# A change to a kernel

A Trainium2 kernel in raw Bass. Each change is traced through the code before it is run; then its result is given, and at the end why.

## The inputs

From the reference program:

~~~python
kernel_name = 'mk_xattn_ffn_d1_seqx_r2_1de055'
~~~

The reference program's inputs, by name, type and shape:

~~~text
x: float32 [2, 1024, 2048]
pos_BxS: int32 [2, 1024]
ctx_1024: float32 [2, 2048, 512]
L0_xattn_attn_read_w: float32 [512, 3, 4]
L0_xattn_attn_read_g: float32 [1536]
L0_xattn_attn_read_b: float32 [1536]
L0_xattn_qkv_w: float32 [3, 512, 512]
L0_xattn_attn_wod_w: float32 [520, 512]
L0_xattn_attn_wab_w: float32 [112, 512]
L0_xattn_attn_wab_b: float32 [112]
L0_xattn_attn_du_w: float32 [512, 8]
L0_xattn_attn_du_b: float32 [512]
L0_xattn_mlp_read_w: float32 [512, 2, 4]
L0_xattn_mlp_read_g: float32 [1024]
L0_xattn_mlp_read_b: float32 [1024]
L0_xattn_mlp_wod_w: float32 [520, 2048]
L0_xattn_mlp_wab_w: float32 [112, 2048]
L0_xattn_mlp_wab_b: float32 [112]
L0_xattn_mlp_du_w: float32 [512, 8]
L0_xattn_mlp_du_b: float32 [512]
L0_ffn_weight_q: int32 [2048, 2048]
L0_ffn_scale: float32 [2048, 32]
L0_ffn_zp: float32 [2048, 32]
L0_ffn_bias: float32 [2048]
~~~

## The kernel

This version passes the check below. Parts that the changes do not touch are left out, as marked.

~~~python
import math
from contextlib import ExitStack
import numpy as np
import concourse.bass as bass
from concourse import mybir
F32 = mybir.dt.float32
F32R = mybir.dt.float32r
I32 = mybir.dt.int32
BF16 = mybir.dt.bfloat16
ALU = mybir.AluOpType
ACT = mybir.ActivationFunctionType
AX = mybir.AxisListType.X
ds = bass.ds
P = 128
B, L, D = 2, 1024, 2048
T = B * L
H, C = 512, 4
RH = 16
HS = H // RH
DR = 8
NH, HD = 16, 32
M = 2048
NA = (C - 1) * RH
NAB = NA + C * RH
NW = H + DR + NAB
G = 64
EPS = 1e-5
TILES = T // P
KD, KH, KM = D // P, H // P, M // P
QT = L // P
HEADS = B * NH
CH = 4
# ... lines 33 to 38 stand in the diff
        self.reg, self.off, self.tiles = reg, off, tiles
    def __sub__(self, n):
        return Step(self.reg, self.off - n, self.tiles)
    def exists(self):
        return self.reg is not None or self.off >= 0
    def at(self, per=1, extra=0):
        if self.reg is None:
            return per * self.off + extra
        return self.reg * per + (self.off * per + extra)
    def turn(self, ring, per, extra=0):
        if self.reg is None:
            return per * (self.off // ring) + extra
        return self.reg * (per // ring) + (self.off // ring * per + extra)
def steps(eng, tiles, depth, unroll, body, peel=0, start=0, after=None):
    head = -(-max(depth, peel) // unroll) * unroll
    turns = (tiles - head) // unroll
    for s in range(start, head):
        body(Step(None, s, tiles), s % unroll, lambda d, s=s: 0 <= s - d < tiles)
    if turns:
        with eng.Fori(0, turns) as i:
            base = i * unroll
            for j in range(unroll):
                body(Step(base, head + j, tiles), j, lambda d: True)
    for s in range(head + turns * unroll, tiles + depth):
        body(Step(None, s, tiles), s % unroll, lambda d, s=s: 0 <= s - d < tiles)
        if after is not None and s >= tiles:
            after(s - tiles)
def count(tile, per, event):
    if tile.reg is None and tile.off >= tile.tiles:
        return per * tile.tiles
    assert per * tile.off + event > 0
    return tile.at(per, event)
# ... lines 71 to 75 left out
TAKEN = []
def allocators(nc, ctx, tag=""):
    def sb(name, shape, dt=F32):
        return ctx.enter_context(nc.sbuf_tensor(tag + name, shape, dt))
    def ps(name, shape, dt=F32):
        return ctx.enter_context(nc.psum_tensor(tag + name, shape, dt))
    def sem(name):
        handle = nc.alloc_semaphore(name=tag + name)
        TAKEN.append(handle)
        return handle
    return sb, ps, sem
def shelf(nc, tag, start, end):
    at = start
    def put(name, shape, dt=F32):
        nonlocal at
        handle = nc.alloc_sbuf_tensor_at(tag + name, shape, dt, offset=at)
        at += -(-4 * math.prod(shape[1:]) // 32) * 32
        assert at <= end, (tag, name, at, end)
        return handle
    return put
# ... lines 96 to 98 left out
def spread(ap, *dims):
    return ap.broadcast_to(list(dims))
def build_constants(nc, ctx, io):
    sb, ps, sem = allocators(nc, ctx, "c_")
    k = {}
    k["ident"] = sb("ident", [P, P])
# ... lines 105 to 108 left out
        sb2, _, sem = allocators(nc, c, "c_")
# ... lines 110 to 134 left out
def build_qkv(nc, io, k, zone):
    HD2 = HD // 2
    with ExitStack() as ctx:
        _, _, sem = allocators(nc, ctx, "s1_")
        O = 3
        OW = O * HD
        sb = shelf(nc, "s1_", zone["keep"], zone["tables"])
# ... lines 142 to 144 left out
        sb = shelf(nc, "s1_", zone["tables"] + 4 * zone["slot"], zone["end"])
# ... lines 146 to 155 left out
        sb = shelf(nc, "s1_", zone["small"], zone["keep"])
# ... lines 157 to 163 left out
        inv = sb("q_inv", [P, HD2])
# ... lines 165 to 167 left out
        w_in, small_in, blk, dve_w, act_w, pe_w, d = (sem(n) for n in
# ... lines 169 to 275 left out
        sb = shelf(nc, "s1_", zone["tables"], zone["tables"] + 4 * zone["slot"])
# ... lines 277 to 295 left out
        sb = shelf(nc, "s1_", zone["raw"], zone["end"])
# ... lines 297 to 595 left out
        return dict(sync=sync, tensor=tensor, scalar=scalar, gpsimd=gpsimd, vector=vector, rows_read=rows_read, stored=stored,
                    state_stored=state_stored, projected=projected, reads_out=reads_out, banks_out=banks_out,
                    outputs_out=outputs_out, values_made=values_made, added=added)
def build_attention(nc, io, k, zone, qkv):
    with ExitStack() as ctx:
        _, _, sem = allocators(nc, ctx, "s2_")
# ... lines 602 to 615 left out
        sb = shelf(nc, "s2_", zone["tables"], zone["end"])
# ... lines 617 to 622 left out
        sb = shelf(nc, "s2_", zone["small"], zone["keep"])
# ... lines 624 to 643 left out
        av_mm, o_ok = sem("av_mm"), sem("o_ok")
        o_out = [sem(f"o_out{i}") for i in range(2)]
        LAST = 4
# ... lines 647 to 655 left out
        def sync_ahead(sp, i):
# ... lines 657 to 687 left out
        def tensor(pe):
            def scores(s, p, g):
# ... lines 690 to 700 left out
                for qi, off in rows[g]:
                    at, kk = off, 0
                    while kk < (qi + 1) * P:
                        n = min((qi + 1) * P - kk, 512 - at % 512)
                        last = kk + n == (qi + 1) * P
# ... lines 706 to 778 left out
        def vector_ahead(dve, i):
            if i == 1:
                for g in range(SG - 1):
                    maxima(dve, Step(None, 0, HEADS), 0, g)
# ... lines 783 to 882 left out
        def outputs_out(pe):
            pe.wait_ge(o_ok, 2 * HEADS)
        return dict(sync_ahead=sync_ahead, sync=sync, vector_ahead=vector_ahead, tensor=tensor, scalar=scalar, gpsimd_ahead=gpsimd_ahead, gpsimd=gpsimd, vector=vector, stored=stored, values_read=values_read,
                    tables_read=tables_read, scores_out=scores_out, outputs_out=outputs_out)
def build_write1(nc, io, k, zone, qkv, att):
    HW = H // 2
    S0 = DR + 1
# ... lines 890 to 893 left out
    with ExitStack() as ctx:
        _, _, sem = allocators(nc, ctx, "s3_")
        sb = shelf(nc, "s3_", zone["keep"], zone["tables"])
        wh = sb("w_wh", [P, KH, NW], F32R)
# ... lines 898 to 918 stand in the diff
        m32 = sb("w_m32", [P, HD])
        flat64 = sb("w_flat", [P, P])
        wraw0 = shelf(nc, "s3_", zone["raw"] + 20 * 1024, zone["end"])("w_raw0", [P, 2, NW])
        wraw1 = shelf(nc, "s3_", zone["raw"] + 8 * 1024, zone["end"])("w_raw1", [P, 2, NW])
        braw = shelf(nc, "s3_", zone["raw"] + 13 * 1024 + 256, zone["end"])("w_braw", [P, NW])
        sb = shelf(nc, "s3_", zone["XB"], zone["XA"])
# ... lines 925 to 927 left out
        sb = shelf(nc, "s3_", zone["E"], zone["end"])
# ... lines 929 to 931 left out
        yn = sb("w_yn", [P, 2, H])
# ... lines 933 to 939 stand in the diff
        psA, psB, psD, psX, psT0, psT1, psR = banks(
# ... lines 941 to 951 stand in the diff
            if i == 2:
                qkv["projected"](sp)
                qkv["added"](sp, TILES)
                sp.sem_inc(k["settled"], 1)
# ... lines 956 to 973 stand in the diff
            dve.tensor_reduce(m32[:], k["ident"][:].rearrange("p (c j) -> p j c", c=C), AX, ALU.max)\
# ... lines 975 to 980 stand in the diff
            pool.memset(spf[:, 0:HD], 0.0).then_inc(ready, 1)
            pool.wait_ge(prep, 2)
            pool.sem_inc(k["settled"], 1)
            pool.wait_ge(rw_in, 16)
            pool.tensor_tensor(spf[:, HD:].rearrange("p (t j) -> p t j", j=HD),
                               spread(rw[:].rearrange("p t o -> p (t o)").unsqueeze(2), P, KD * 2, HD),
                               spread(m32[:].unsqueeze(1), P, KD * 2, HD), ALU.mult).then_inc(ready, 1)
            for part, raw in enumerate((wraw0, wraw1)):
                pool.wait_ge(w_hi, part + 1)
                pool.tensor_tensor(wl[:, 2 * part:2 * part + 2], raw[:], wh[:, 2 * part:2 * part + 2], ALU.subtract)\
                    .then_inc(w_lo, 1)
            pool.wait_ge(w_hi, 3)
# ... lines 993 to 999 stand in the diff
            return io[name][b * HEADS // B:(b + 1) * HEADS // B].rearrange(folded, j=width)
        def load_sums(sp, b):
            att["stored"](sp, (b + 1) * HEADS // B)
# ... lines 1003 to 1006 left out
        def store_inverse(sp, b):
            sp.wait_ge(rec_ok, b + 1)
# ... lines 1009 to 1015 stand in the diff
        ab_mm, pa_ok = sem("ab_mm"), sem("pa_ok")
        dl_mm, dl_ok, d_mm = sem("dl_mm"), sem("dl_ok"), sem("d_mm")
        low_e, relu_ok, sg_ok, den_ok, inv_ok, gate_ok = (sem(n) for n in
            ("low_e", "relu_ok", "sg_ok", "den_ok", "inv_ok", "gate_ok"))
        g_ok, t_ok = sem("g_ok"), sem("t_ok")
        sp_e, delta_ok, ab_ok, bar_ok = sem("sp_e"), sem("delta_ok"), sem("ab_ok"), sem("bar_ok")
        prod_ok, res_ok = sem("prod_ok"), sem("res_ok")
        t_mm, t_ev, r_mm = sem("t_mm"), sem("t_ev"), sem("r_mm")
        n_e, ln_e, yn_ok = sem("n_e"), sem("ln_e"), sem("yn_ok")
        g_mm, g_ev = sem("g_mm"), sem("g_ev")
        st_out = [sem(f"st_out{p}") for p in range(2)]
        t_out = [sem(f"t_out{p}") for p in range(2)]
# ... lines 1028 to 1039 left out
        LAST = 4
# ... lines 1041 to 1049 left out
        def load_state(sp, s, q):
            if (s - 3).exists():
                sp.wait_ge(t_ok, count(s - 3, C, C))
            sp.sem_inc(k["settled"], 1)
            if (s - 3).exists():
                sp.wait_ge(res_ok, count(s - 3, C, SKIP))
            sp.sem_inc(k["settled"], 1)
            sp.dma_start(hin[:, q], io["hsD"][ds((s - 1).at(P), P), :]).then_inc(h_in[q], 16)
        def sync_ahead(sp, i):
# ... lines 1059 to 1062 left out
            if i == 2:
                att["values_read"](sp)
                load_outputs(sp, Step(None, 0, TILES), 0)
                load_inverse(sp, 0)
                att["tables_read"](sp)
# ... lines 1068 to 1075 stand in the diff
                if s.reg is None and s.off == 2:
                    load_sums(sp, 1)
                if s.reg is None and s.off == 3:
                    store_inverse(sp, 1)
                if s.reg is None and s.off == 4:
# ... lines 1081 to 1085 left out
                if live(3):
                    sp.wait_ge(res_ok, count(s - 3, C, C))
                    sp.sem_inc(k["settled"], 1)
                    sp.dma_start(io["hs2"][ds((s - 3).at(P), P), :], res[:, q]).then_inc(st_out[q], 16)
# ... lines 1090 to 1097 left out
        def tensor(pe, after):
# ... lines 1099 to 1116 left out
            def product(s, side, live):
# ... lines 1118 to 1120 left out
                elif live(3):
                    pe.wait_ge(t_ev, count(s - 3, 4, 3))
                elif (s - 2).exists():
                    pe.wait_ge(pa_ok, count(s - 2, 2, 2))
# ... lines 1125 to 1127 left out
                for kt in range(KH):
                    for a, b in ((yh, wh), (yh, wl), (yl, wh)):
                        mm = pe.matmul(bank[:, 0:n], a[:, kt], b[:, kt, cols], start=False,
                                       stop=(kt == KH - 1 and a is yl))
                mm.then_inc(ab_mm, 1)
# ... lines 1133 to 1149 stand in the diff
                    pe.wait_ge(dl_ok, count(s - 1, 1, 1))
                if live(3):
                    pe.wait_ge(t_ev, count(s - 3, 4, (4, 2)[o]))
# ... lines 1153 to 1156 left out
                mm.then_inc(g_mm, 1)
            def deltas(s):
                pe.wait_ge(dl_ok, count(s - 1, 1, 1))
                if (s - 2).exists():
                    pe.wait_ge(res_ok, count(s - 2, C, FIRST + 1))
                pe.matmul(psD[:], dlT[:], du[:], start=True, stop=True).then_inc(d_mm, 1)
            def read(s):
                pe.wait_ge(t_ev, count(s - 3, 4, 4))
# ... lines 1165 to 1171 left out
                                       spf[:, HD + kt * 2 * HD - lead:HD + (kt + 1) * 2 * HD],
                                       start=True, stop=True)
# ... lines 1174 to 1187 stand in the diff
                    turn(s, q, 2)
                if live(1):
                    product(s, 0, live)
                if live(3):
# ... lines 1192 to 1201 stand in the diff
                if live(1):
# ... lines 1203 to 1208 stand in the diff
                act.wait_ge(ab_ok, count(s - 2, 1, 1))
                if c == 0:
                    if (s - 3).exists():
                        act.wait_ge(res_ok, count(s - 3, C, C))
                else:
                    act.wait_ge(res_ok, count(s - 2, C, SKIP if c == 1 else FIRST))
                act.activation((psX, psD, psX)[c][:], ab[:, c], ACT.Exp, scale=-1.0).then_inc(bar_ok, 1)
            def evacuate(s, j):
                act.wait_ge(t_mm, count(s - 3, 4, j + 1))
                if j == 0 and (s - 4).exists():
                    act.wait_ge(r_mm, count(s - 4, 1, 1))
                bank = (psT[0], psT[1], psB, psT[0])[j]
                act.activation(hT[:, 4 * j:4 * j + 4].rearrange("p t j -> p (t j)"), bank[:], ACT.Copy)\
                   .then_inc(t_ev, 1)
# ... lines 1223 to 1304 left out
        def gpsimd(pool, after):
# ... lines 1306 to 1327 left out
            def gains(s, q):
# ... lines 1329 to 1342 left out
                pool.tensor_tensor(slots(g[:, q]), spread(outs.unsqueeze(1), P, C - 1, HS, RH),
                                   rows16(gate[:, 4], C - 1), ALU.mult).then_inc(g_ok, 1)
            def body(s, p, live):
# ... lines 1346 to 1349 left out
                if live(0):
# ... lines 1351 to 1353 left out
                    pool.tensor_tensor(yraw[:], ypart[:, p, 0], ypart[:, p, 1], ALU.add).then_inc(o_ok, 1)
# ... lines 1355 to 1358 left out
                    gains(s, q)
# ... lines 1360 to 1365 stand in the diff
                    dve.wait_ge(ln_e, count(s - 5, 2, 1))
# ... lines 1367 to 1375 left out
            def normalise(s):
                view = psR[:].rearrange("p b (t o j) -> p b t o j", o=2, j=HD)
                dve.wait_ge(ln_e, count(s - 4, 2, 2))
                for o in range(2):
                    if (s - 5).exists():
                        dve.wait_ge(g_mm, count(s - 5, 2, o + 1))
# ... lines 1382 to 1397 left out
            def deltas(s):
# ... lines 1399 to 1405 left out
                dve.tensor_tensor(slots(ab[:]), spread(delta.unsqueeze(1), P, C - 1, HS, RH),
                                  rows16(gate[:, 0], C - 1), ALU.mult).then_inc(ab_ok, 1)
            def skip(s, q):
                dve.wait_ge(ab_ok, count(s - 1, 1, 1))
                dve.wait_ge(t_ok, count(s - 1, C, SKIP))
                dve.tensor_tensor(psD[:], psD[:], t[:, C - 1], ALU.mult).then_inc(prod_ok, 1)
# ... lines 1412 to 1416 left out
                dve.tensor_tensor(block_plane(res[:, q], C - 1), psD[:].rearrange("p (t j) -> p t j", j=HD),
                                  plane(hin[:, q], C - 1).rearrange("p (t j) -> p t j", j=HD), ALU.add)\
                   .then_inc(res_ok, 1)
            def body(s, p, live):
# ... lines 1421 to 1428 stand in the diff
                    update(s, p, 1)
                if live(0):
                    dve.wait_ge(o_mm, count(s, 1, 1))
                    dve.wait_ge(o_ok, count(s, 1, 1))
                    dve.tensor_tensor(psA[:], psA[:], yraw[:], ALU.mult).then_inc(o_norm, 1)
# ... lines 1434 to 1437 left out
                if live(0):
                    dve.wait_ge(y_hi, count(s, 1, 1))
                    dve.tensor_tensor(yl[:].rearrange("p t j -> p (t j)"), psA[:], yh[:].rearrange("p t j -> p (t j)"),
                                      ALU.subtract).then_inc(y_lo, 1)
                if live(1):
                    deltas(s)
                    skip(s, q)
# ... lines 1445 to 1451 stand in the diff
    HW = H // 2
    S0 = DR + 1
    PA, PB = DR + NA + HW, HW + NA + RH
    A0, O0 = S0, S0 + NA
    B0 = O0 + H
    K0 = B0 + NA
    with ExitStack() as ctx:
        _, _, sem = allocators(nc, ctx, "s5_")
# ... lines 1460 to 1466 stand in the diff
        one_c = sb("w_one", [P, 1])
        eps_c = sb("w_eps", [P, 1])
        sb = shelf(nc, "s5_", zone["W"], zone["XB"])
# ... lines 1470 to 1472 left out
        hT = sb("w_hT", [P, KD, P])
        g = sb("w_g", [P, C - 1, H])
# ... lines 1475 to 1481 stand in the diff
        hin = sb("w_hin", [P, 2, D])
        res = sb("w_res", [P, 2, D])
        sb = shelf(nc, "s5_", zone["S"], zone["W"])
# ... lines 1485 to 1488 left out
        sb = shelf(nc, "s5_", zone["S"], zone["S"] + 2 * zone["slot"])
        wraw = sb("w_raw", [P, RW, PT, NW])
# ... lines 1491 to 1493 left out
            ("w_psT0", [P, 512]), ("w_psT1", [P, 512]))
# ... lines 1495 to 1500 stand in the diff
        ab_mm, pa_ok = sem("ab_mm"), sem("pa_ok")
        dl_mm, dl_ok, d_mm = sem("dl_mm"), sem("dl_ok"), sem("d_mm")
        sp_e, relu_ok, sg_ok, den_ok, inv_ok, gate_ok = sem("sp_e"), sem("relu_ok"), sem("sg_ok"), sem("den_ok"), sem("inv_ok"), sem("gate_ok")
        g_ok, t_ok = sem("g_ok"), sem("t_ok")
        delta_ok, ab_ok, bar_ok = sem("delta_ok"), sem("ab_ok"), sem("bar_ok")
        prod_ok, sub_ok, res_ok = sem("prod_ok"), sem("sub_ok"), sem("res_ok")
        st_e, ln_e, xn_ok = sem("st_e"), sem("ln_e"), sem("xn_ok")
        t_mm, t_ev = sem("t_mm"), sem("t_ev")
        st_out = [sem(f"st_out{p}") for p in range(2)]
        t_out = sem("t_out")
        def planes(ap, blocks=False):
            return ap.rearrange("p (t c j) -> p c t j" if blocks else "p (c t j) -> p c t j", c=C, j=HD)
        def cells(ap):
# ... lines 1514 to 1520 left out
        LAST = 5
        def sync_ahead(sp, i):
            if i == 0:
                sp.wait_ge(cleared, 1)
                sp.wait_ge(mlp["x_lo"], 2 * TILES)
                sp.wait_ge(mlp["w_lo"], KM)
# ... lines 1527 to 1533 stand in the diff
        def scalar_ahead(act, i):
# ... lines 1535 to 1541 left out
            act.activation(wh[:, i * PT:(i + 1) * PT], wraw[:, i % RW], ACT.Copy).then_inc(w_hi, 1)
        def vector_ahead(dve, i):
            if i == 0:
                dve.wait_ge(mlp["mm_u"], 7 * KS)
                dve.wait_ge(stored["w_out"], 16 * stored["groups"])
# ... lines 1547 to 1562 stand in the diff
        def load_y(sp, s):
            if (s - 1).exists():
# ... lines 1565 to 1568 left out
            sp.dma_start(yraw[:].rearrange("p t j -> p (t j)"),
                         io["mlpT"][ds(s.at(), 1)].rearrange("o p f -> (o p) f")).then_inc(y_in, 16)
        def sync(sp, after):
            sp.wait_ge(mlp["mm_u"], CHUNKS * KM)
            sp.wait_ge(mlp["mo_ok"], CHUNKS * KM)
            def body(s, p, live):
                if live(2):
# ... lines 1576 to 1578 left out
                    sp.dma_start(hin[:, p], io["hs2"][ds((s - 2).at(P), P), :]).then_inc(h_in[p], 16)
                if live(0):
                    load_y(sp, s)
                if live(4):
                    sp.wait_ge(res_ok, count(s - 4, 1, 1))
                    sp.sem_inc(k["settled"], 1)
                if live(3):
                    sp.dma_start(xin[:], io["xP"][ds((s - 3).at(P), P), :]).then_inc(xin_in, 16)
                if live(4):
                    sp.dma_start(io["x3"][ds((s - 4).at(P), P), :], res[:, p]).then_inc(st_out[p], 16)
                if live(5):
                    sp.wait_ge(t_ev, count(s - 5, 4, 4))
                    sp.sem_inc(k["settled"], 1)
                    sp.dma_start(io["xnT"][ds((s - 5).at(), 1)].rearrange("o p f -> (o p) f"),
                                 hT[:].rearrange("p t j -> p (t j)")).then_inc(t_out, 16)
            steps(sp, TILES, LAST + 1, 2, body, LAST + 2, start=1, after=after)
        def drained(sp):
            sp.wait_ge(t_out, 16 * TILES)
# ... lines 1597 to 1603 stand in the diff
                n = cols.stop - cols.start
                if kt == 0:
                    pe.matmul(bank[:, 0:n], c64[:], brow[:, cols], start=True, stop=False)
                for a, b in ((yh, wh), (yh, wl), (yl, wh)):
                    mm = pe.matmul(bank[:, 0:n], a[:, p, kt], b[:, kt, cols], start=False,
                                   stop=(kt == KM - 1 and a is yl))
# ... lines 1610 to 1620 stand in the diff
                    pe.wait_ge(t_ev, count(s - 5, 4, 4))
                pe.matmul(psT[1][:], dlT[:], du[:], start=True, stop=True).then_inc(d_mm, 1)
            def turn(s, live, j):
                if j == 0:
                    pe.wait_ge(xn_ok, count(s - 4, 1, 1))
                    if live(2):
                        pe.wait_ge(dl_ok, count(s - 2, 1, 1))
# ... lines 1628 to 1630 left out
                else:
                    pe.wait_ge(t_ev, count(s - 4, 4, j - 1))
# ... lines 1633 to 1681 left out
        def scalar(act, after, amid, between, early):
# ... lines 1683 to 1703 left out
            def normalise(s, p):
# ... lines 1705 to 1711 left out
                act.activation(st[:, 5:6], st[:, 3:4], ACT.Copy, scale=st[:, 4:5]).then_inc(ln_e, 1)
# ... lines 1713 to 1716 left out
            def evacuate(s, j):
                act.wait_ge(t_mm, count(s - 4, 4, j + 1))
                if j == 0 and (s - 5).exists():
                    act.wait_ge(t_out, dma_count(s - 5, 1, 1))
                act.activation(hT[:, 4 * j:4 * j + 4].rearrange("p t j -> p (t j)"), psT[j % 2][:], ACT.Copy)\
                   .then_inc(t_ev, 1)
            def body(s, p, live):
# ... lines 1724 to 1726 left out
                    hi_y(act, s, p, 0)
                if live(2):
# ... lines 1729 to 1735 stand in the diff
                        early()
                if live(0):
# ... lines 1738 to 1754 left out
        def gpsimd(pool, after):
# ... lines 1756 to 1775 left out
            def gains(s, p):
# ... lines 1777 to 1780 left out
                pool.tensor_tensor(slots(g[:]), spread(outs.unsqueeze(1), P, C - 1, HS, RH),
                                   rows16(gate[:, 3], C - 1), ALU.mult).then_inc(g_ok, 1)
                if (s - 3).exists():
                    pool.wait_ge(prod_ok, count(s - 3, 1, 1))
                pool.tensor_tensor(t[:, C - 1].rearrange("p (s r) -> p s r", r=RH), outs,
                                   spread(pa[:, p, K0:].unsqueeze(1), P, HS, RH), ALU.mult).then_inc(g_ok, 1)
                pool.wait_ge(g_ok, count(s - 2, 2, 2))
                pool.wait_ge(h_in[p], dma_count(s - 2, 2, 1))
                pool.tensor_tensor(cells(t[:, 0:C - 1]), planes(hin[:, p], blocks=True)[:, 0:C - 1], cells(g[:]),
                                   ALU.subtract).then_inc(t_ok, 1)
# ... lines 1791 to 1796 left out
                    gains(s, p)
            steps(pool, TILES, LAST, 2, body, LAST + 1, after=after)
# ... lines 1799 to 1804 stand in the diff
                dve.tensor_tensor(flat(psAB[:]), flat(psAB[:]), flat(t[:]), ALU.mult).then_inc(prod_ok, 1)
                dve.wait_ge(prod_ok, count(s - 3, 1, 1))
# ... lines 1807 to 1817 left out
                dve.tensor_tensor(res[:, q], flat(psAB[:]), xin[:], ALU.add).then_inc(res_ok, 1)
            def statistics(s, q):
                dve.wait_ge(res_ok, count(s - 3, 1, 1))
# ... lines 1821 to 1827 left out
            def gates(s, p):
                if (s - 3).exists():
                    dve.wait_ge(res_ok, count(s - 3, 1, 1))
# ... lines 1831 to 1836 left out
                delta = psAB[:, C - 1].rearrange("p (s r) -> p s r", r=RH)
# ... lines 1838 to 1843 stand in the diff
                    if not live(1):
# ... lines 1845 to 1848 left out
                elif live(3):
                    amid(2)
                if live(3):
                    statistics(s, 1 - p)
            steps(dve, TILES, LAST, 2, body, LAST + 1, after=after)
        first = Step(None, 0, TILES)
        return dict(sync=sync, tensor=tensor, scalar=scalar, gpsimd=gpsimd, vector=vector, sync_ahead=sync_ahead,
                    scalar_ahead=scalar_ahead, vector_ahead=vector_ahead, load_y=lambda sp: load_y(sp, first),
                    hi_y=lambda act, half: hi_y(act, first, 0, half),
                    ab_mm=ab_mm, pa_ok=pa_ok, y_lo=y_lo, t_out=t_out, st_out=st_out, res_ok=res_ok, t_ev=t_ev, drained=drained)
def build_mlp(nc, io, k, zone, w1, plane):
    UNITS = CHUNKS * KM
    WIDE = UNITS - 12
    with ExitStack() as ctx:
        _, _, sem = allocators(nc, ctx, "s4_")
        sb = shelf(nc, "s4_", zone["S"], zone["W"])
# ... lines 1865 to 1869 left out
        sb = shelf(nc, "s4_", zone["W"], zone["XB"])
# ... lines 1871 to 1885 left out
        asked, split = (0, 1, 3, 4), (2, 3, 5, 6)
# ... lines 1887 to 1907 left out
            sp.wait_ge(w1["t_out"][tile % 2], 16 * (tile // 2 + 1))
# ... lines 1909 to 1932 left out
        def sync_ahead(sp, i):
# ... lines 1934 to 2059 left out
        return dict(sync=sync, tensor=tensor, scalar=scalar, vector=vector, sync_ahead=sync_ahead, tensor_ahead=tensor_ahead,
                    scalar_ahead=scalar_ahead, gpsimd_ahead=gpsimd_ahead, mm_u=mm_u, mo_ok=mo_ok, x_lo=x_lo, w_lo=w_lo, spare_out=mo_out[2:], spare=WIDE // 4)
def build_plane(nc, io, k, zone):
    GR = P // (G // C)
    RING = 3
    with ExitStack() as ctx:
        _, _, sem = allocators(nc, ctx, "s7_")
        sb = shelf(nc, "s7_", zone["E"], zone["end"])
# ... lines 2068 to 2075 left out
        def second(i):
# ... lines 2077 to 2110 left out
        return dict(load=load, less_zero=less_zero, times_scale=times_scale, difference=difference, store=store,
                    w_out=w_out, d_out=d_out, groups=C * KH)
def build_ffn(nc, io, k, zone, w2):
    PAIRS = TILES // 2
    HK = KD // 2
# ... lines 2116 to 2167 left out
    with ExitStack() as ctx:
        _, _, sem = allocators(nc, ctx, "s6_")
        W, XA, XB, S, slot = zone["W"], zone["XA"], zone["XB"], zone["S"], zone["slot"]
        sb = shelf(nc, "s6_", W, W + 5 * slot)
# ... lines 2172 to 2179 left out
        sb = shelf(nc, "s6_", start, XA + 7616 + 80896)
# ... lines 2181 to 2186 left out
        sb = shelf(nc, "s6_", XB, XA)
        pool_of += [sb(f"f_acc{n}", [P, H]) for n in range(12, 28)]
        sb = shelf(nc, "s6_", S, W)
# ... lines 2190 to 2192 left out
        sb = shelf(nc, "s6_", W + 6 * slot, W + 7 * slot)
# ... lines 2194 to 2270 left out
        def sync_ahead(sp, i):
# ... lines 2272 to 2401 left out
        def lo_x(dve, u):
            dve.wait_ge(x_hi, u + 1)
            dve.tensor_tensor(xl[u % 4][:], whole_x(u), xh[u % 3][:], ALU.subtract).then_inc(x_lo, 1)
        def lo_piece(dve, n):
            q, kt = n // HK, n % HK
            dve.wait_ge(w_hi, n + 1)
            dve.tensor_tensor(low(q, kt), whole_w(n), high(q, kt), ALU.subtract).then_inc(w_lo, 1)
        def finish(dve, u):
            dve.wait_ge(mm_ok, u + 1)
            for (half, n, sign), cell in zip(product(u)[3], touched(u)):
# ... lines 2412 to 2415 left out
                elif cell not in late or u > late[cell]:
                    dve.wait_ge(b_ok, bias_of[cell] + 1)
                last_add[cell] = u
                dve.tensor_tensor(acc(cell)[:], acc(cell)[:], psF[u % 2][:], ALU.add if sign > 0 else ALU.subtract).then_inc(y_ok, 1)
        def vector_ahead(dve, i):
            if i == 0:
                lo_x(dve, 0)
                lo_x(dve, 1)
                for n in range(HK):
                    lo_piece(dve, n)
                lo_x(dve, 2)
                finish(dve, 0)
                lo_x(dve, 3)
                finish(dve, 1)
            if i == 1:
                lo_x(dve, 6)
            if i == 2:
                finish(dve, 5)
                lo_x(dve, 7)
                for n in range(HK + 4, 2 * HK):
                    lo_piece(dve, n)
                finish(dve, 6)
        def vector_amid(dve, i):
# ... lines 2439 to 2526 left out
        return dict(sync=sync, tensor=tensor, scalar=scalar, gpsimd=gpsimd, vector=vector, sync_ahead=sync_ahead,
                    tensor_ahead=tensor_ahead, scalar_ahead=scalar_ahead, vector_ahead=vector_ahead, gpsimd_ahead=gpsimd_ahead,
                    tensor_amid=tensor_amid, scalar_amid=scalar_amid, scalar_between=scalar_between, scalar_early=scalar_early, vector_amid=vector_amid)
def build_rest(nc, io, k, zone):
    held = len(TAKEN)
# ... lines 2532 to 2538 stand in the diff
    for handle in spent:
        nc.release_semaphore(handle)
    held = len(TAKEN)
    w2 = build_write2(nc, io, k, zone, mlp, plane, cleared)
    ffn = build_ffn(nc, io, k, zone, w2)
    renewed = TAKEN[held:]
    with nc.Block() as block:
# ... lines 2546 to 2577 left out
        def _(pool):
# ... lines 2579 to 2584 left out
            for handle in renewed:
                pool.sem_clear(handle)
            pool.sem_inc(cleared, 1)
# ... lines 2588 to 2590 left out
        def _(dve):
            def ahead(i):
                if i == 1:
                    w1["prepare_vector"](dve)
                att["vector_ahead"](dve, i)
            qkv["vector"](dve, ahead)
            att["vector"](dve, lambda i: w1["vector_ahead"](dve, i))
            w1["vector"](dve)
            mlp["vector"](dve, w2["vector_ahead"])
            w2["vector"](dve, lambda i: ffn["vector_ahead"](dve, i), lambda i: ffn["vector_amid"](dve, i))
            ffn["vector"](dve)
def lay_out(nc):
    base = -(-nc.sbuf_base // 1024) * 1024
    slot, half = 8 * 1024, 32 * 1024
    zone = {"slot": slot, "half": half, "S": base, "W": base + 3 * slot}
    zone["XB"] = zone["W"] + KS * slot
    zone["XA"] = zone["XB"] + half
    zone["E"] = zone["XA"] + half
# ... lines 2609 to 2619 left out
        io[name] = nc.dram_tensor(name, shape, F32).ap()
# ... lines 2621 to 2623 left out
        zone = lay_out(nc)
# ... lines 2625 to 2676 left out
    io = {n: nc.dram_tensor(n, v.shape, mybir.dt.from_np(v.dtype), kind="ExternalInput").ap() for n, v in arrays.items()}
# ... lines 2678 to 2681 left out
~~~

## The check

Each version is built for the chip and then run in the instruction-level simulator with its race detector on. The run must end, and the outputs must be finite and agree with the reference within bounds. A version can fail by a data race, a semaphore race, a deadlock, NaN or inf, wrong values, a read of memory that it has not written, or a refusal by the build. The simulator fills memory that was never written with NaN and refuses most reads of bytes that still belong to an earlier tile. The race detector takes semaphore waits and drains, with what follows from them, as order. Queue order serves between TensorE's matmuls and transposes, except in the row-tile case below; on another engine it does not order a compute instruction's write after an earlier compute instruction's read, whatever the distance. It also counts as data races, when nothing orders them, two engines on one PSUM bank and 32-partition quadrant, reads included; two matmuls from different row tiles of one tiling mode into one bank and quadrant; and two Pool instructions in which different Q7 cores both read or both write the same 16 partitions, the cores being counted from each operand's start partition. A wait on an engine's compute instruction covers its earlier compute instructions. Most reads of SBUF or PSUM bytes last written under another tensor's name are refused, padding included.

## Change 1, to the kernel above

~~~diff
--- before.py
+++ after.py
@@ -33,6 +33,7 @@
 CHUNKS = TILES // CH
 KS = KM // 2
 NEG = -1e30
+LOW = 32
 EXP_LN_SET = 6
 class Step:
     def __init__(self, reg, off, tiles):
@@ -898,21 +899,24 @@
         wl = sb("w_wl", [P, KH, NW], F32R)
         brow = sb("w_brow", [P, NW], F32R)
         c64 = sb("w_c64", [P, P], F32R)
-        du = sb("w_du", [S0, H])
+        du = sb("w_du", [3 * LOW, H], F32R)
         spf = sb("w_spf", [P, KD * 2 * HD + HD])
-        pick = sb("w_pick", [NH, KH, P])
+        pick = sb("w_pick", [2 * NH, KH, P], F32R)
         pa = sb("w_pa", [P, 2, 1 + NW])
         one_c = sb("w_one", [P, 1])
         eps_c = sb("w_eps", [P, 1])
         gam = sb("w_gam", [P, 2 * KH])
         bet = sb("w_bet", [P, 2 * KH])
+        second = sb("w_second", [P, 1])
+        duraw = nc.alloc_sbuf_tensor_at("s3_w_duraw", [3 * LOW, H], F32, offset=zone["keep"] + 2 * KH * NW * 4 + NW * 4 + P * 4)
         sb = shelf(nc, "s3_", zone["tables"], zone["XB"])
         yraw = sb("w_y", [P, KH * P])
         yh = sb("w_yh", [P, KH, P], F32R)
         yl = sb("w_yl", [P, KH, P], F32R)
-        sb = shelf(nc, "s3_", zone["S"], zone["S"] + 4 * zone["slot"] // 2)
+        sb = shelf(nc, "s3_", zone["S"], zone["S"] + 3 * zone["slot"])
         ypart = sb("w_yp", [P, 2, 2, KH * P])
-        rr = sb("w_rr", [NH, B, L])
+        rr = sb("w_rr", [2 * NH, B, L])
+        rs = sb("w_rs", [2 * NH, B, L], F32R)
         sb = shelf(nc, "s3_", zone["small"] + zone["slot"] // 4 * 3, zone["keep"])
         sums = sb("w_sums", [P, B, HEADS // B * L // P])
         rw = sb("w_rw", [P, KD, 2])
@@ -933,7 +937,8 @@
         gT = sb("w_gT", [P, 2, 2, KH * P])
         sp_ = sb("w_sp", [P, H + NA])
         gate = sb("w_gate", [P, 5, NA])
-        dlT = sb("w_dlT", [S0, P])
+        dlT = sb("w_dlT", [3 * LOW, P], F32R)
+        zd = sb("w_zd", [P, 3 * LOW])
         nst = sb("w_nst", [P, 2, 6])
         nmv = sb("w_nmv", [P, 2, 2])
         nsc = sb("w_nsc", [P, 2, 2])
@@ -941,11 +946,13 @@
             nc, "s3_", ("w_psA", [P, 512]), ("w_psB", [P, 512]), ("w_psD", [P, 512]), ("w_psX", [P, 512]),
             ("w_psT0", [P, 512]), ("w_psT1", [P, 512]), ("w_psR", [P, 2, 512]))
         psT = [psT0, psT1]
-        psL = psT[1][0:S0, 0:P]
+        psL = psT[1][0:3 * LOW, 0:P]
         w_in = [sem(f"w_in{i}") for i in range(2)]
         rw_in, small_in = sem("rw_in"), sem("small_in")
         sums_in, rec_ok, rec_out, rr_in = sem("sums_in"), sem("rec_ok"), sem("rec_out"), sem("rr_in")
         w_hi, prep, w_lo, ready = sem("w_hi"), sem("prep"), sem("w_lo"), sem("ready")
+        du_zero, du_in, du_ok, pick_ok, rs_ok, z_zero, z_ok = (sem(n) for n in
+            ("du_zero", "du_in", "du_ok", "pick_ok", "rs_ok", "z_zero", "z_ok"))
         def prepare_sync(sp, i):
             if i == 0:
                 sp.dma_start(wraw0[:], io["wo1"][:, 0:2]).then_inc(w_in[0], 16)
@@ -956,18 +963,18 @@
                 sp.dma_start(wraw1[:], io["wo1"][:, 2:4]).then_inc(w_in[1], 16)
                 sp.dma_start(rw[:], io["wr2"]).then_inc(rw_in, 16)
                 sp.dma_start(braw[:], io["bsm1"]).then_inc(small_in, 16)
-                sp.dma_start(du[:], io["du1"]).then_inc(small_in, 16)
                 sp.dma_start(gam[:], io["g2"]).then_inc(small_in, 16)
                 sp.dma_start(bet[:], io["b2"]).then_inc(small_in, 16)
+                sp.wait_ge(du_zero, 1)
+                for j in range(3):
+                    sp.dma_start(duraw[j * LOW:j * LOW + S0], io["du1"]).then_inc(du_in, 16)
         def prepare_scalar(act):
             act.wait_ge(prep, 2)
             act.activation(c64[:], flat64[:], ACT.Copy).then_inc(ready, 1)
-            act.activation(pick[:].rearrange("h g (n d) -> h (g n) d", d=HD),
-                           spread(k["ident"][0:NH, 0:NH].unsqueeze(2), NH, NH, HD), ACT.Copy).then_inc(ready, 1)
             for part, raw in enumerate((wraw0, wraw1)):
                 act.wait_ge(w_in[part], 16)
                 act.activation(wh[:, 2 * part:2 * part + 2], raw[:], ACT.Copy).then_inc(w_hi, 1)
-            act.wait_ge(small_in, 64)
+            act.wait_ge(small_in, 48)
             act.activation(brow[:], braw[:], ACT.Copy).then_inc(w_hi, 1)
         def prepare_vector(dve):
             dve.memset(flat64[:], 1.0 / 64).then_inc(prep, 1)
@@ -975,6 +982,7 @@
                .then_inc(prep, 1)
         def prepare_gpsimd(pool):
             qkv["projected"](pool)
+            pool.memset(duraw[:], 0.0).then_inc(du_zero, 1)
             pool.memset(one_c[:], 1.0).then_inc(ready, 1)
             pool.memset(eps_c[:], EPS).then_inc(ready, 1)
             pool.memset(pa[:, :, 0:1], 1.0).then_inc(ready, 1)
@@ -993,7 +1001,7 @@
             pool.sem_inc(k["settled"], 1)
             pool.wait_ge(w_lo, 2)
             pool.tensor_tensor(brow[64:P, :], braw[64:P, :], brow[64:P, :], ALU.subtract).then_inc(ready, 1)
-            pool.wait_ge(ready, 8)
+            pool.wait_ge(ready, 7)
         folded = "n (q j) -> (n q) j"
         width = HEADS // B * L // P
         def half_of(name, b):
@@ -1009,7 +1017,27 @@
             sp.dma_start(half_of("oR", b), sums[:, b]).then_inc(rec_out, 16)
         def load_inverse(sp, b):
             sp.wait_ge(rec_out, 16 * (b + 1))
-            sp.dma_start(rr[:, b], io["oR"][b * NH:(b + 1) * NH]).then_inc(rr_in, 16)
+            for j in range(2):
+                sp.dma_start(rr[j * NH:(j + 1) * NH, b], io["oR"][b * NH:(b + 1) * NH]).then_inc(rr_in, 16)
+        def split_inverse(dve, b):
+            dve.wait_ge(rr_in, 32 * (b + 1))
+            dve.tensor_copy(rs[:, b], rr[:, b]).then_inc(rs_ok, 1)
+            dve.wait_ge(rs_ok, 2 * b + 1)
+            dve.scalar_tensor_tensor(rs[:, b], rr[:, b], second[0:2 * NH, :], rs[:, b], ALU.mult, ALU.subtract).then_inc(rs_ok, 1)
+        def prepare_tables(dve):
+            ident = k["ident"]
+            dve.wait_ge(ready, 7)
+            dve.tensor_tensor(pick[:].rearrange("h g (n d) -> h (g n) d", d=HD),
+                              spread(ident[0:2 * NH, NH:2 * NH].unsqueeze(2), 2 * NH, NH, HD),
+                              spread(ident[0:2 * NH, 0:NH].unsqueeze(2), 2 * NH, NH, HD), ALU.subtract).then_inc(pick_ok, 1)
+            dve.tensor_reduce(second[0:2 * NH, :], ident[0:2 * NH, NH:2 * NH], AX, ALU.max).then_inc(pick_ok, 1)
+            rounded = pa[2 * LOW:, 1, 2 * LOW:2 * LOW + H][0:LOW].bitcast(F32R)
+            dve.wait_ge(du_in, 48)
+            dve.tensor_copy(rounded, duraw[2 * LOW:3 * LOW]).then_inc(du_ok, 1)
+            dve.tensor_copy(du[0:2 * LOW], duraw[0:2 * LOW]).then_inc(du_ok, 1)
+            dve.wait_ge(du_ok, 2)
+            dve.tensor_tensor(du[2 * LOW:3 * LOW], duraw[2 * LOW:3 * LOW], rounded.bitcast(F32), ALU.subtract).then_inc(du_ok, 1)
+            dve.wait_ge(pick_ok, 2)
         o_in = [sem(f"o_in{p}") for p in range(2)]
         o_ok, o_mm, o_norm, y_hi, y_lo = sem("o_ok"), sem("o_mm"), sem("o_norm"), sem("y_hi"), sem("y_lo")
         h_in = [sem(f"h_in{p}") for p in range(2)]
@@ -1068,8 +1096,12 @@
                 load_state(sp, Step(None, 1, TILES), 0)
                 load_outputs(sp, Step(None, 1, TILES), 1)
         def vector_ahead(dve, i):
+            if i == 0:
+                prepare_tables(dve)
             if i == 1:
                 invert_sums(dve, 0)
+            if i == 3:
+                split_inverse(dve, 0)
         def sync(sp, after):
             def body(s, p, live):
                 q = 1 - p
@@ -1133,17 +1165,17 @@
             def spread_sums(s):
                 if (s - 1).exists():
                     pe.wait_ge(pa_ok, count(s - 1, 2, 1))
-                inv = rr[:].rearrange("h b t -> h (b t)")[:, ds(s.at(P), P)]
+                inv = rs[:].rearrange("h b t -> h (b t)")[:, ds(s.at(P), P)]
                 for c in range(KH):
                     mm = pe.matmul(psA[:, c * P:(c + 1) * P], pick[:, c], inv, start=True, stop=True)
                 mm.then_inc(o_mm, 1)
             def turn_small(s, q, live):
-                pe.wait_ge(pa_ok, count(s - 1, 2, 1))
+                pe.wait_ge(z_ok, count(s - 1, 2, 2))
                 if live(3):
                     pe.wait_ge(t_ev, count(s - 3, 4, 2))
                 elif (s - 2).exists():
                     pe.wait_ge(dl_ok, count(s - 2, 1, 1))
-                pe.transpose(psL, pa[:, q, 0:S0], k["ident"][:]).then_inc(dl_mm, 1)
+                pe.transpose(psL, zd[:], k["ident"][:]).then_inc(dl_mm, 1)
             def turn_read(s, o, live):
                 pe.wait_ge(yn_ok, count(s - 4, 2, o + 1))
                 if o == 1 and live(1):
@@ -1174,14 +1206,14 @@
                 mm.then_inc(r_mm, 1)
             att["scores_out"](pe)
             pe.wait_ge(w_lo, 2)
-            pe.wait_ge(ready, 8)
-            pe.wait_ge(rr_in, 16)
+            pe.wait_ge(ready, 7)
+            pe.wait_ge(pick_ok, 2)
+            pe.wait_ge(du_ok, 3)
+            pe.wait_ge(rs_ok, 2)
             def body(s, p, live):
                 q = 1 - p
                 if s.reg is None and s.off == 3:
                     att["outputs_out"](pe)
-                if s.reg is None and s.off == 5:
-                    pe.wait_ge(rr_in, 32)
                 if live(3):
                     turn(s, q, 0)
                     turn(s, q, 1)
@@ -1192,10 +1224,10 @@
                     turn(s, q, 3)
                 if live(1):
                     product(s, 1, live)
+                if live(0):
+                    spread_sums(s)
                 if live(1):
                     turn_small(s, q, live)
-                if live(0):
-                    spread_sums(s)
                 if live(4):
                     turn_read(s, 0, live)
                     turn_read(s, 1, live)
@@ -1203,6 +1235,8 @@
                     deltas(s)
                 if live(3):
                     read(s)
+                if s.reg is None and s.off == 5:
+                    pe.wait_ge(rs_ok, 4)
             steps(pe, TILES, LAST, 2, body, LAST + 2, after=after)
         def scalar(act, after):
             def bar(s, c):
@@ -1360,6 +1394,17 @@
             steps(pool, TILES, LAST, 2, body, LAST + 2, after=after)
         def vector(dve):
             att["outputs_out"](dve)
+            dve.memset(zd[:], 0.0).then_inc(z_zero, 1)
+            dve.wait_ge(z_zero, 1)
+            dve.wait_ge(ready, 7)
+            def split_low(s, q):
+                dve.wait_ge(pa_ok, count(s - 1, 2, 1))
+                if (s - 2).exists():
+                    dve.wait_ge(dl_mm, count(s - 2, 1, 1))
+                cells = zd[:].rearrange("p (g j) -> p g j", j=LOW)
+                dve.tensor_copy(cells[:, 0:3:2, 0:S0].bitcast(F32R), spread(pa[:, q, 0:S0].unsqueeze(1), P, 2, S0)).then_inc(z_ok, 1)
+                dve.wait_ge(z_ok, count(s - 1, 2, 1))
+                dve.tensor_tensor(cells[:, 1, 0:S0].bitcast(F32R), pa[:, q, 0:S0], cells[:, 0, 0:S0], ALU.subtract).then_inc(z_ok, 1)
             def statistics(s):
                 dve.wait_ge(r_mm, count(s - 4, 1, 1))
                 if (s - 5).exists():
@@ -1421,8 +1466,12 @@
                 q = 1 - p
                 if live(4):
                     statistics(s)
+                if s.reg is None and s.off == 5:
+                    split_inverse(dve, 1)
                 if live(2):
                     update(s, p, 0)
+                if live(1):
+                    split_low(s, q)
                 if live(4):
                     normalise(s)
                 if live(2):
@@ -1445,7 +1494,7 @@
                 if s.reg is None and s.off == 2:
                     invert_sums(dve, 1)
             steps(dve, TILES, LAST, 2, body, LAST + 2)
-        return dict(sync_ahead=sync_ahead, vector_ahead=vector_ahead, prepare_sync=prepare_sync, prepare_scalar=prepare_scalar,
+        return dict(kept=[o_ok, o_mm, r_mm, g_mm, g_ok, t_ok, res_ok, t_ev] + t_out, sync_ahead=sync_ahead, vector_ahead=vector_ahead, prepare_sync=prepare_sync, prepare_scalar=prepare_scalar,
                     prepare_vector=prepare_vector, prepare_gpsimd=prepare_gpsimd, sync=sync, tensor=tensor, scalar=scalar, gpsimd=gpsimd, vector=vector, o_ok=o_ok, o_mm=o_mm,
                     r_mm=r_mm, g_mm=g_mm, g_ok=g_ok, t_ok=t_ok, res_ok=res_ok, t_ev=t_ev, t_out=t_out)
 def build_write2(nc, io, k, zone, mlp, stored, cleared):
@@ -1460,7 +1509,8 @@
         sb = shelf(nc, "s5_", zone["XA"], zone["end"])
         brow = sb("w_brow", [P, NW], F32R)
         c64 = sb("w_c64", [P, P], F32R)
-        du = sb("w_du", [S0, H])
+        du = sb("w_du", [3 * LOW, H], F32R)
+        duraw = nc.alloc_sbuf_tensor_at("s5_w_duraw", [3 * LOW, H], F32, offset=zone["XA"] + NW * 4 + P * 4)
         braw = sb("w_braw", [P, NW])
         wl = sb("w_wl", [P, KM, NW], F32R)
         wh = sb("w_wh", [P, KM, NW], F32R)
@@ -1475,7 +1525,8 @@
         pa = sb("w_pa", [P, 2, 1 + NW])
         sp_ = sb("w_sp", [P, H + NA])
         gate = sb("w_gate", [P, 4, NA])
-        dlT = sb("w_dlT", [S0, P])
+        dlT = sb("w_dlT", [3 * LOW, P], F32R)
+        zd = sb("w_zd", [P, 3 * LOW])
         nst = sb("w_nst", [P, 4, 6])
         st = sb("w_st", [P, 6])
         sb = shelf(nc, "s5_", zone["XB"], zone["XA"])
@@ -1495,6 +1546,7 @@
         psT = [psT0, psT1]
         w_in = [sem(f"w_in{i}") for i in range(RW)]
         small_in, w_hi, w_lo, prep, one_ok = (sem(n) for n in ("small_in", "w_hi", "w_lo", "prep", "one_ok"))
+        du_zero, du_in, z_zero, z_ok = sem("du_zero"), sem("du_in"), sem("z_zero"), sem("z_ok")
         y_in, y_hi, y_lo = sem("y_in"), sem("y_hi"), sem("y_lo")
         h_in = [sem(f"h_in{p}") for p in range(2)]
         xin_in = sem("xin_in")
@@ -1527,7 +1579,9 @@
             if i == RW - 1:
                 sp.wait_ge(mlp["mm_u"], 7 * KS)
                 sp.dma_start(braw[:], io["bsm2"]).then_inc(small_in, 16)
-                sp.dma_start(du[:], io["du2"]).then_inc(small_in, 16)
+                sp.wait_ge(du_zero, 1)
+                for j in range(3):
+                    sp.dma_start(duraw[j * LOW:j * LOW + S0], io["du2"]).then_inc(du_in, 16)
             if i >= RW:
                 sp.wait_ge(w_lo, i + 1 - RW)
             sp.dma_start(wraw[:, i % RW], io["wo2"][:, i * PT:(i + 1) * PT]).then_inc(w_in[i % RW], 16)
@@ -1547,16 +1601,24 @@
                 dve.wait_ge(stored["d_out"], 16 * stored["groups"] // 2)
                 for out in mlp["spare_out"]:
                     dve.wait_ge(out, 16 * mlp["spare"])
+                dve.memset(duraw[:], 0.0).then_inc(du_zero, 1)
             if i == RW:
                 dve.memset(one_c[:], 1.0).then_inc(one_ok, 1)
                 dve.memset(eps_c[:], EPS).then_inc(one_ok, 1)
                 dve.memset(psT[0][:, 0:P], 1.0 / 64).then_inc(prep, 1)
                 dve.wait_ge(prep, 1)
                 dve.tensor_copy(c64[:], psT[0][:, 0:P]).then_inc(prep, 1)
-                dve.wait_ge(small_in, 32)
+                dve.wait_ge(small_in, 16)
                 dve.tensor_copy(brow[:], braw[:]).then_inc(prep, 1)
                 dve.wait_ge(prep, 3)
                 dve.tensor_tensor(brow[64:P, :], braw[64:P, :], brow[64:P, :], ALU.subtract).then_inc(prep, 1)
+                dve.wait_ge(prep, 4)
+                rounded = braw[2 * LOW:3 * LOW, 0:H].bitcast(F32R)
+                dve.wait_ge(du_in, 48)
+                dve.tensor_copy(rounded, duraw[2 * LOW:3 * LOW]).then_inc(prep, 1)
+                dve.tensor_copy(du[0:2 * LOW], duraw[0:2 * LOW]).then_inc(prep, 1)
+                dve.wait_ge(prep, 6)
+                dve.tensor_tensor(du[2 * LOW:3 * LOW], duraw[2 * LOW:3 * LOW], rounded.bitcast(F32), ALU.subtract).then_inc(prep, 1)
             dve.wait_ge(w_hi, i + 1)
             part = slice(i * PT, (i + 1) * PT)
             dve.tensor_tensor(wl[:, part], wraw[:, i % RW], wh[:, part], ALU.subtract).then_inc(w_lo, 1)
@@ -1597,7 +1659,7 @@
             for out in st_out:
                 sp.wait_ge(out, 16 * TILES // len(st_out))
         def tensor(pe, after, amid):
-            pe.wait_ge(prep, 4)
+            pe.wait_ge(prep, 7)
             pe.wait_ge(w_lo, parts)
             def multiply(p, kt, side):
                 bank, cols = (psA, slice(0, PA)) if side == 0 else (psB, slice(PA, NW))
@@ -1610,11 +1672,10 @@
                 if kt == KM - 1:
                     mm.then_inc(ab_mm, 1)
             def turn_small(s):
-                pe.wait_ge(pa_ok, count(s - 2, 2, 1))
-                pe.wait_ge(one_ok, 3)
+                pe.wait_ge(z_ok, count(s - 2, 2, 2))
                 if (s - 5).exists():
                     pe.wait_ge(t_ev, count(s - 5, 4, 3))
-                pe.transpose(psT[0][0:S0, 0:P], pa[:, s.off % 2, 0:S0], k["ident"][:]).then_inc(dl_mm, 1)
+                pe.transpose(psT[0][0:3 * LOW, 0:P], zd[:], k["ident"][:]).then_inc(dl_mm, 1)
             def deltas(s):
                 pe.wait_ge(dl_ok, count(s - 2, 1, 1))
                 if (s - 5).exists():
@@ -1729,7 +1790,7 @@
                     act.wait_ge(dl_mm, count(s - 2, 1, 1))
                     if (s - 3).exists():
                         act.wait_ge(d_mm, count(s - 3, 1, 1))
-                    act.activation(dlT[:], psT[0][0:S0, 0:P], ACT.Copy).then_inc(dl_ok, 1)
+                    act.activation(dlT[:], psT[0][0:3 * LOW, 0:P], ACT.Copy).then_inc(dl_ok, 1)
                     if not live(1):
                         amid()
                     elif not live(0):
@@ -1799,6 +1860,17 @@
         def vector(dve, after, amid):
             dve.wait_ge(mlp["mm_u"], CHUNKS * KM)
             dve.memset(pa[:, :, 0:1], 1.0).then_inc(one_ok, 1)
+            dve.memset(zd[:], 0.0).then_inc(z_zero, 1)
+            dve.wait_ge(z_zero, 1)
+            dve.wait_ge(one_ok, 3)
+            def split_low(s, p):
+                dve.wait_ge(pa_ok, count(s - 2, 2, 1))
+                if (s - 3).exists():
+                    dve.wait_ge(dl_mm, count(s - 3, 1, 1))
+                cells = zd[:].rearrange("p (g j) -> p g j", j=LOW)
+                dve.tensor_copy(cells[:, 0:3:2, 0:S0].bitcast(F32R), spread(pa[:, p, 0:S0].unsqueeze(1), P, 2, S0)).then_inc(z_ok, 1)
+                dve.wait_ge(z_ok, count(s - 2, 2, 1))
+                dve.tensor_tensor(cells[:, 1, 0:S0].bitcast(F32R), pa[:, p, 0:S0], cells[:, 0, 0:S0], ALU.subtract).then_inc(z_ok, 1)
             def update(s, q):
                 dve.wait_ge(bar_ok, count(s - 3, 1, 1))
                 dve.wait_ge(t_ok, count(s - 3, 1, 1))
@@ -1838,6 +1910,8 @@
                 dve.tensor_tensor(slots(psAB[:, 0:C - 1]), spread(delta.unsqueeze(1), P, C - 1, HS, RH),
                                   rows16(gate[:, 0], C - 1), ALU.mult).then_inc(ab_ok, 1)
             def body(s, p, live):
+                if live(2):
+                    split_low(s, p)
                 if live(3):
                     update(s, 1 - p)
                 if live(2):
@@ -2532,7 +2606,9 @@
     qkv = build_qkv(nc, io, k, zone)
     att = build_attention(nc, io, k, zone, qkv)
     spent = TAKEN[held:]
+    first = len(TAKEN)
     w1 = build_write1(nc, io, k, zone, qkv, att)
+    spent += [handle for handle in TAKEN[first:] if not any(handle is kept for kept in w1["kept"])]
     plane = build_plane(nc, io, k, zone)
     mlp = build_mlp(nc, io, k, zone, w1, plane)
     cleared = nc.alloc_semaphore(name="cleared")
~~~

### Trace

1. Hunks in order.
 - `LOW = 32`.
 - write1 allocations: `du` [96,512] F32R, `duraw` over it, `pick` [32,..], `second`, `rr` [32,..], new `rs`, S shelf end 16 to 24 KiB.
 - write1 `dlT` [96,128], new `zd`, `psL` 96 rows of psT1, seven semaphores.
 - `prepare_*`: du loaded three times behind `du_zero`; `small_in` 64 to 48; `ready` 8 to 7.
 - `load_inverse` doubled; `split_inverse`, `prepare_tables` new, hooked at ahead 0 and 3.
 - PE: `spread_sums` reads `rs` and moves ahead of `turn_small`; `turn_small` reads `zd`; waits on `pick_ok`, `du_ok`, `rs_ok`.
 - DVE: `split_low`, `split_inverse(1)` at body 5.
 - write2: the same du/zd scheme, `prep` 4 to 7.
 - `build_rest`: most write1 semaphores join `spent`.

2. Is `duraw` on `du`? The shelf order is wh, wl, brow, c64, du. NW = 512+8+48+64 = 632. wh and wl are 4*632*4 = 10112 bytes each (316*32), brow 2528 (79*32), c64 512. The offset `2 * KH * NW * 4 + NW * 4 + P * 4` is the same sum, with no padding between, so the overlay is exact. In write2, brow and c64 precede du, and `NW * 4 + P * 4` agrees.

3. Who writes the 96 rows? Pool memsets `duraw`, SP waits `du_zero`, and three DMAs fill rows 0-8, 32-40, 64-72. DVE waits `du_in` 48, the full total. `rounded` is written from duraw rows 64-95; du[0:64] from duraw[0:64]; after `du_ok` 2, du[64:96] = duraw minus rounded. Each duraw read sees bytes last written as duraw, since the du write covers only partitions 0-63 first. In-place element order is one to one. Rows 9-31 of each group are zero.

4. Is the scratch in `pa[..., 1, 64:576]` safe? Pool wrote only column 0. The later evacuation into that half follows ab_mm, and PE passes `du_ok` 3 before any product. Closed by `pe.wait_ge(du_ok, 3)`.

5. Counts. `ready`: c64, one_c, eps_c, pa, spf twice, brow = 7. `small_in`: braw, gam, bet = 48. No printed waiter still asks 8 or 64; omitted lines cannot be judged.

6. Arithmetic of the inverse. `second` is 0 for h<16 and 1 for h>=16. `pick` is -1 at (n,n) and +1 at (16+n,n). `rs` becomes -round(x) below and x-round(x) above. The product is round(x) + (x-round(x)), which is x. The in-place step waits `rs_ok` 2b+1. `pick_ok` 2 orders `second`.

7. Could `rr_in` 32 be met by b=1 loads? They follow `store_inverse(sp, 1)` at SP body 3, which waits `rec_ok` 2, given by `invert_sums(dve, 1)` at DVE body 2, after the DVE's wait for 32. No mixing.
 PE reads b=1 from tile 8; `rs_ok` 4 is waited at the end of body 5. DVE gives it in body 5 after `statistics`, which needs r_mm of tile 1 from PE body 4. No cycle.

8. Arithmetic of the deltas. `zd` groups 0 and 2 hold the rounded value, group 1 the remainder; du groups hold hi, hi, lo. The product is hi*hi + lo*hi + hi*lo: right to the dropped lo*lo. The memset covers columns 9-31. `dlT` and `du` are written as F32R.

9. The `split_low` loop in write1. Body 1: tile 0, waits pa_ok 1, no dl_mm; z_ok 1, 2. Body 2: waits pa_ok 3, dl_mm 1; z_ok 3, 4. Body 16: tile 15, pa_ok 31, dl_mm 15; z_ok 31, 32. PE waits z_ok 2, 4, ..., 32. The zd overwrite follows the previous transpose. The pa half is rewritten after a later ab_mm, which PE issues after its z_ok wait.

10. Does the early DVE wait on pa_ok close a cycle? The first half of pa for tile s-1 follows PE `product(s, 0)`, which precedes `turn_small`. `spread_sums` already waited the same pa_ok, and o_norm waits o_mm, so pa_ok never depended on o_norm. `bar` asks for res_ok up to FIRST, given by `update(s, p, 0)` before `split_low`. The move of `spread_sums` removes the z_ok wait from o_mm's path. No cycle in the printed lines; the ACT body is left out.

11. write2's `split_low` runs first in the body for tile s-2, parity p, as the old `s.off % 2`. It asks pa_ok 2(s-2)+1 and dl_mm s-2. `one_ok` reaches 3 through DVE's own memset. `prep` runs 1..7, and `rounded` overwrites braw only after prep 4, when its last reader is done. The ACT place of the pa evacuation is left out.

12. Space. S shelf: ypart 8192, rr 8192, rs 8192 = 24576 = 3 slots exactly, so the assert holds. The third slot's other users (attention before, mlp's S shelf after) are in omitted lines. The first rs write follows rr_in, and so SP's `att["values_read"]`. After the phase, `o_mm`, which now covers rs, is kept for others. zd adds 384 bytes to shelf E in write1 and to its own shelf in write2; those totals cannot be formed.

13. PSUM. psL widens to three quadrants of psT1, but `turn` already wrote all of them, so the waits were already needed. The f32r matmuls start at partition 0: no differing row tiles appear.

14. Semaphores in `build_rest`. write1 handles outside `kept` are released and can be reused by write2 or ffn, and Pool clears all `renewed` before `cleared`. Is the clear after write1's last waits on DVE, ACT and PE? Pool leaves its own write1 steps earlier than those engines; whatever Pool waits for just before the clear is in omitted lines. The kept list equals the exported names, so every use outside write1 by a printed name is covered.

15. A second clear question: DVE increments write2's `du_zero` at ahead 0, and only SP visibly waits `cleared`. DVE first waits mm_u 56, w_out, d_out and spare_out 16*13. Those last are mlp stores near units 50 and 51; whether they are issued after SP's `cleared` wait is not printed. Formerly DVE's first act there was a wait on w_hi, fed through SP's cleared loads. The suspicion stays open, without a printed line that makes it a fault.

16. Weighing. Data, shapes, counts and the printed orders agree throughout. No certain fault is found. The riskiest new access is the zd overwrite against the earlier transpose, closed by `dve.wait_ge(dl_mm, count(s - 2, 1, 1))`. The remaining doubt is the semaphore clear of steps 14 and 15, which would show as a semaphore race. The forecast is a pass with that reserve.

Verdict before the run: it passes the check (chance of passing: 64 in 100).

### Result

The version failed with a semaphore race.

~~~text
SemaphoreRace: DVE (I-17721) increments semaphore 249:s5_du_zero from 0 to 1 but is not ordered after Pool (I-14894), which cleared it: on hardware the increment may land before that and be discarded.
~~~

## Trying a fix

Step 15 left this fault open: I-17721 is DVE's write2 `duraw` memset incrementing semaphore 249, `s5_du_zero`, from 0 to 1, and I-14894 is Pool's clear of it. Only SP visibly waits `cleared`; DVE must wait it directly before that memset, its first write2 increment.

~~~diff
--- before.py
+++ after.py
@@ -1602,4 +1602,5 @@
                 for out in mlp["spare_out"]:
                     dve.wait_ge(out, 16 * mlp["spare"])
+                dve.wait_ge(cleared, 1)
                 dve.memset(duraw[:], 0.0).then_inc(du_zero, 1)
             if i == RW:
~~~

Pool increments `cleared` after clearing every renewed handle, so the new wait puts the memset's increment after the clear. It should add no cycle: later in the same call DVE already waits `w_hi`, fed by loads that SP issues after its own `cleared` wait. Later DVE increments follow in queue. No count or space changes. The rest of write2 and the ffn has not been shown clean, so a hidden race in left-out lines is the main risk. Chance of passing: 77 in 100.

The patched version deadlocked.

~~~text
DeadlockException: Deadlock detected!
simulate(): machine quiescent with 12 timeline(s) still parked — deadlock:
  Core 0: ACT waits for PE, PE waits for DVE, DVE waits for ACT.
  The program has branches, so an instruction said to be still to come may never run.
  Core 0: ACT is stuck at I-13527 (EventSemaphore, just before kernel.py:1794): s5_dl_mm (Sem108) is 15 and must be >= 16. PE I-8429 (Matmult, kernel.py:1679) would add 1, but comes 1 instruction after I-8428, where PE is stuck.
  Core 0: PE is stuck at I-8428 (EventSemaphore, just before kernel.py:1679): s5_z_ok (Sem252) is 30 and must be >= 32. DVE I-18085 (TensorCopy, kernel.py:1872) would add 1, but comes 15 instructions after I-18058, where DVE is stuck; 1 more instruction would add to it.
  Core 0: DVE is stuck at I-18058 (TensorTensor, kernel.py:2483): s6_w_hi (Sem162) is 2 and must be >= 3. ACT I-13531 (Activat
~~~

### A second try, on top of the first

The semaphore race is gone; a deadlock that it hid now shows. PE needs `s5_z_ok` 32 for tile 15's transpose and has 30; ACT needs its `dl_mm` 16 and has 15; DVE needs `s6_w_hi` 3 and has 2. The message is cut at ACT I-13531, likely the supply.
DVE's `after(0)` follows body 16, and its third `lo_piece` asks `w_hi` 3. ACT's `amid()` follows its body 17 wait for `dl_mm` 16. The change's `split_low` for tile 15 stands in DVE body 17, behind `after(0)`.
That split must precede the third piece. Just there, not sooner, the old program's DVE parked while `pa_ok` 31 still arrived, so no new dependency enters. Write1's `split_low` has no such hook.

~~~diff
--- before.py
+++ after.py
@@ -1912,5 +1912,5 @@
                                   rows16(gate[:, 0], C - 1), ALU.mult).then_inc(ab_ok, 1)
             def body(s, p, live):
-                if live(2):
+                if live(2) and not (s.reg is None and s.off == TILES + 1):
                     split_low(s, p)
                 if live(3):
@@ -1926,5 +1926,7 @@
                 if live(3):
                     statistics(s, 1 - p)
-            steps(dve, TILES, LAST, 2, body, LAST + 1, after=after)
+            def split_last():
+                split_low(Step(None, TILES + 1, TILES), (TILES + 1) % 2)
+            steps(dve, TILES, LAST, 2, body, LAST + 1, after=lambda i: after(i, split_last))
         first = Step(None, 0, TILES)
         return dict(sync=sync, tensor=tensor, scalar=scalar, gpsimd=gpsimd, vector=vector, sync_ahead=sync_ahead,
@@ -2493,9 +2495,11 @@
                 last_add[cell] = u
                 dve.tensor_tensor(acc(cell)[:], acc(cell)[:], psF[u % 2][:], ALU.add if sign > 0 else ALU.subtract).then_inc(y_ok, 1)
-        def vector_ahead(dve, i):
+        def vector_ahead(dve, i, split_last):
             if i == 0:
                 lo_x(dve, 0)
                 lo_x(dve, 1)
                 for n in range(HK):
+                    if n == 2:
+                        split_last()
                     lo_piece(dve, n)
                 lo_x(dve, 2)
@@ -2675,5 +2679,5 @@
             w1["vector"](dve)
             mlp["vector"](dve, w2["vector_ahead"])
-            w2["vector"](dve, lambda i: ffn["vector_ahead"](dve, i), lambda i: ffn["vector_amid"](dve, i))
+            w2["vector"](dve, lambda i, split_last: ffn["vector_ahead"](dve, i, split_last), lambda i: ffn["vector_amid"](dve, i))
             ffn["vector"](dve)
 def lay_out(nc):
~~~

Tile 15's split now waits `pa_ok` 31 and `dl_mm` 15, raises `z_ok` to 32, and so frees the transpose, ACT's `amid()` and the third piece. Body 17 skips the split, so the counts stay 1 to 32, and 17 is odd, so the half of `pa` is the same. `HK` is 8, so piece 2 exists. The remaining risk is the tail: ffn loads over write2 memory, in left-out lines, might race, and values are still unproven. Chance of passing: 70 in 100.

The patched version passed the check.

The run confirms that both the race and the deadlock are gone; the patched version was not run on a chip. The patch cures both faults and keeps the whole change, but the ffn's `vector_ahead` now calls write2's last split. The first try's "must wait it directly before" is too strict: an ordered chain ahead of the increment would serve. That the old DVE "parked while `pa_ok` 31 still arrived" rests partly on left-out lines.

## Why change 1 failed

The rule for the race, from its message, is that an increment meant for a semaphore's new use must be ordered after the clear that comes before that use. Before the change DVE's increments in this hook stood behind `dve.wait_ge(w_hi, i + 1)`, and that, through the load and ACT's copy, behind SP's wait (ACT's own wait for the load is left out); the new memset does not.

A chip could be harmed: engines synchronise only through semaphores, and the message says the increment may be discarded. SP's `sp.wait_ge(du_zero, 1)` would then never end and the run would hang (not run). If the clear lands first, nothing is lost.

The rule for the deadlock: a wait can end only if its supplier does not wait, directly or through other engines, for something later in the waiter's own queue. Before the change, PE's `turn_small` waited for `pa_ok` and `one_ok`, so the last transpose needed no DVE instruction of body 17. Waiting for the split's semaphore gave it one, behind the ffn hook.

The trace in hindsight. Step 15 found the exact place of the race but weighed it wrongly: "The suspicion stays open, without a printed line that makes it a fault." That reverses the burden. An increment of a cleared semaphore needs a line that orders it after the clear, and no printed line in `vector_ahead` at `i == 0` does so. Step 15 had itself named the earlier protection, the wait on `w_hi`, and the memset stands ahead of it.

Step 16 kept this doubt and rightly said that it would show as a semaphore race, yet it forecast a pass. Its "the printed orders agree throughout" is false: no printed line orders the memset's increment after the clear, and DVE's order around the ffn hook was not followed. Step 14's doubt, whether old waits are over before the clear, is a different pair; the patched version keeps that code unchanged.

The deadlock was missed. Step 10 looked for a cycle in write1 alone. Step 11 noted that write2's split runs first in its body, but checked only its parity, its counts and the scratch in `braw`, not what the `after` hook puts into DVE's queue before the last tile's split. The recounted numbers hold: 632 columns, 10112 bytes, 24576 bytes, `mm_u` 56 and 13 stores.

To carry over. When a new increment is put on a semaphore that another engine clears for reuse, look for a wait on the clear's signal, direct or through a chain, ahead of that increment on its own engine; a wait on the consumer's engine does not by itself order the producer. When work moves into another engine's queue, follow that queue through the hooks of the next phase, up to the last tile.
